# A change to a kernel

A Trainium2 kernel in raw Bass. Each change is traced through the code before it is run; then its result is given, and at the end why.

## The inputs

The reference program's inputs, by name, type and shape:

~~~text
x: float32 [32, 64, 512]
ctx_4096: float32 [32, 64, 512]
mask_1x1xSxS2_ff0: float32 [1, 1, 64, 64]
g_xattn: float32 [1]
g_ffn: float32 [1]
L0_xattn_Wq: float32 [4096, 512]
L0_xattn_Wk: float32 [1024, 512]
L0_xattn_Wv: float32 [1024, 512]
L0_xattn_Wo: float32 [512, 4096]
L0_xattn_q_norm_w: float32 [128]
L0_xattn_k_norm_w: float32 [128]
L0_ffn_gate_w: float32 [16, 512]
L0_ffn_w_gate_up: float32 [16, 256, 512]
L0_ffn_w_down: float32 [16, 512, 128]
L0_ffn_shared_w_gate_up: float32 [1024, 512]
L0_ffn_shared_w_down: float32 [512, 512]
~~~

## The kernel

This version passes the check below. Parts that the changes do not touch are left out, as marked.

~~~python
from contextlib import ExitStack
import numpy as np
import concourse.bass as bass
from concourse import mybir
F32 = mybir.dt.float32
F32R = mybir.dt.float32r
BF16 = mybir.dt.bfloat16
I32 = mybir.dt.int32
U32 = mybir.dt.uint32
ALU = mybir.AluOpType
ACT = mybir.ActivationFunctionType
AX = mybir.AxisListType.X
P = 128
B, S, D = 32, 64, 512
T = B * S
KD = D // P
H, KVH, HD = 32, 8, 128
HG = H // KVH
NT = T // P
CT = 2 * P
NC = T // CT
CB = CT // S
STEPS = KVH * NC
E, EI = 16, 128
SI = 512
NB = (2 * T + E * (P - 1)) // P
PAIRS = (NB - 3) // 2
YT = 8
EPS = 1e-5
LN2_GROUPS = ((0, 4), (4, 8), (8, 14), (14, 16))
PLACE = (2, 1, 3, 0)
KV_PIECES = ((0, 1024), (1024, 2048), (2048, 4096), (4096, 6144), (6144, 8192))
def build(nc, x, ctxT, wk, wv, w_att, w_shd, mask, g_x, g_f, q_w, k_w, gate, w_gu, w_dn, out):
# ... lines 34 to 45 stand in the diff
        def sem(name):
            return ctx.enter_context(nc.semaphore(name))
        ident = sb("ident", [P, P])
        mhalf = sb("mhalf", [P, 16])
        maskb = sb("maskb", [P, S])
        gcol = sb("gcol", [P, 2])
        tg = sb("tg", [P, 2])
        qkw = sb("qkw", [P, 2])
        wqk = sb("wqk", [P, 1])
        tri = sb("tri", [P, P])
        trib = sb("trib", [P, P], BF16)
        onesb = sb("onesb", [P, P], BF16)
        ones = sb("ones", [P, E])
        iota_e = sb("iota_e", [P, E])
# ... lines 60 to 65 stand in the diff
            hT = sb("hT", [P, NC, 2, KD, CT], F32R, a)
        with ExitStack() as a:
            act_hl = sb("act_hl", [P, 4, 4, 2, 512], F32R, a)
        with ExitStack() as a:
            sb("below_h2_first", [P, 4096], F32, a)
            h2_first = sb("h2_first", [P, 4, D], F32, a)
        wgu = sb("wgu", [P, E, KD * 2 * EI])
        with ExitStack() as a:
            W = [[sb(f"w{p}{'hl'[q]}", [P, 4096], F32R, a) for q in range(2)] for p in range(2)]
        with ExitStack() as a:
# ... lines 76 to 79 left out
            ye = [sb(f"ye{q}", [P, D], F32, a) for q in range(2)]
            dn_hi = sb("dn_hi", [P, 2048], F32R, a)
            with ExitStack() as b:
                dn_raw = sb("dn_raw", [P, 2048], F32, b)
            dn_lo = sb("dn_lo", [P, 2048], F32R, a)
# ... lines 85 to 87 left out
        with ExitStack() as a:
            sb("below_lgT", [P, 2 * 4096], F32, a)
            lgT = sb("lgT", [3 * E, T], F32, a)
        wpad = sb("wpad", [P, 4 * 4096])
        with ExitStack() as a:
# ... lines 93 to 102 left out
            xt = [sb(f"xt{q}", [P, D], F32, a) for q in range(2)]
            h1 = sb("h1", [P, D], F32, a)
# ... lines 105 to 124 left out
            sm = sb("sm", [P, 8], F32, a)
            rc = sb("rc", [P, 8], F32, a)
        with ExitStack() as a:
            h2 = [sb(f"h2{q}", [P, D], F32, a) for q in range(4)]
            ohr = sb("ohr", [P, 2, NT, P], BF16, a)
        with ExitStack() as a:
            sb("below_ohb", [P, 3 * T], F32, a)
            ohb = sb("ohb", [P, 2, NT, 2, NB], BF16, a)
            tokn = sb("tokn", [P, 2, NT], F32, a)
            tokp = sb("tokp", [P, 1], F32, a)
# ... lines 135 to 141 stand in the diff
        rsm = sb("rsm", [P, NT])
        rsr = sb("rsr", [P, NT])
        cw = sb("cw", [P, 2, NT])
        slf = sb("slf", [P, 2, NT])
        sli = sb("sli", [P, 2, NT], I32)
        nbk = sb("nbk", [P, E])
        endb = sb("endb", [P, E])
        stb = sb("stb", [P, E])
        slr = sb("slr", [P, 2, NT])
        slri = sb("slri", [P, 2, NT], I32)
        ebf = sb("ebf", [1, NB])
        ebi = sb("ebi", [1, NB], I32)
        ebw = sb("ebw", [1, NB], I32)
# ... lines 155 to 162 left out
        with ExitStack() as a:
            xg01 = [sb(f"xg{q}", [P, D], F32, a) for q in range(2)]
# ... lines 165 to 168 left out
        sgt = [sb(f"sgt{q}", [P, D]) for q in range(1)]
        aft = [sb(f"aft{q}", [P, D]) for q in range(1)]
# ... lines 171 to 174 left out
        setup_in, ident_ok, pool_const, const_act, const_dve = (
            sem("setup_in"), sem("ident_ok"), sem("pool_const"), sem("const_act"), sem("const_dve"))
        ctx_in, x_in, k_stored, v_stored = sem("ctx_in"), sem("x_in"), sem("k_stored"), sem("v_stored")
        kvw_in = [sem(f"kvw_in{q}") for q in range(len(KV_PIECES))]
        kvw_hi, kvw_lo, ctx_hi, ctx_lo = sem("kvw_hi"), sem("kvw_lo"), sem("ctx_hi"), sem("ctx_lo")
        k_done, k_sq, k_ss, k_var, k_rt, kn_done = (
            sem("k_done"), sem("k_sq"), sem("k_ss"), sem("k_var"), sem("k_rt"), sem("kn_done"))
        v_done, v_evac, kT_done, kT_evac = sem("v_done"), sem("v_evac"), sem("kT_done"), sem("kT_evac")
        ln_st, ln_mv, ln_var, ln_rt, h_done, hT_done, hT_hi, hT_lo = (
            sem("ln_st"), sem("ln_mv"), sem("ln_var"), sem("ln_rt"), sem("h_done"), sem("hT_done"),
            sem("hT_hi"), sem("hT_lo"))
        w0_in, w_hi, w_lo, acc_zero = sem("w0_in"), sem("w_hi"), sem("w_lo"), sem("acc_zero")
        wr_in, kt_in, vt_in = sem("wr_in"), sem("kt_in"), sem("vt_in")
        q_done, q_copy, q_sq, ss_done, q_var, q_rt = (
            sem("q_done"), sem("q_copy"), sem("q_sq"), sem("ss_done"), sem("q_var"), sem("q_rt"))
        s_done, s_scaled, s_masked, s_max, s_sub, s_exp, s_sum, s_rcp, p_ready = (
            sem("s_done"), sem("s_scaled"), sem("s_masked"), sem("s_max"), sem("s_sub"), sem("s_exp"),
            sem("s_sum"), sem("s_rcp"), sem("p_ready"))
        ss_turned, v_split, pT_hi = sem("ss_turned"), sem("v_split"), sem("pT_hi")
        pT_done, pT_evac, pv_done, a_hi, a_lo, o_done, acc_done = (
            sem("pT_done"), sem("pT_evac"), sem("pv_done"), sem("a_hi"), sem("a_lo"), sem("o_done"),
            sem("acc_done"))
        x3_in, x1_done, st_done, mv_done, var3, rt3, nb_ok, h2_done, h2_act, h2_stored, h2T_done, h2T_hi, h2T_lo = (
            [sem("x3_in0"), sem("x3_in1")], sem("x1_done"), sem("st_done"), sem("mv_done"), sem("var3"), sem("rt3"),
            sem("nb_ok"), sem("h2_done"), sem("h2_act"), [sem(f"h2_stored{q}") for q in range(4)], sem("h2T_done"), sem("h2T_hi"), sem("h2T_lo"))
        shd_in, shd_hi, shd_lo = sem("shd_in"), sem("shd_hi"), sem("shd_lo")
        g_in, g_hi_ok, g_lo_ok, lg_done, lg_evac, lgt_done = (
            sem("g_in"), sem("g_hi_ok"), sem("g_lo_ok"), sem("lg_done"), sem("lg_evac"), sem("lgt_done"))
# ... lines 203 to 209 stand in the diff
        wgu_in, wgu_last, wdn_in = sem("wgu_in"), sem("wgu_last"), sem("wdn_in")
        xg_in, xgT_done, xgT_evac, eg_done, e_sil, e_act, eT_done, eT_evac, ed_done, ye_ok, y_st = (
            [sem(f"xg_in{q}") for q in range(3)], sem("xgT_done"), sem("xgT_evac"), sem("eg_done"),
# ... lines 213 to 219 stand in the diff
            return h2_first[:, n, :] if n < 4 else h2[n % 4][:]
        def group_of(n):
            return 1 + sum(n >= n1 for n0, n1 in LN2_GROUPS)
        def h2_ready(n):
            if n < 4:
                return h2_act, n + 1
# ... lines 226 to 232 stand in the diff
                if z == 3:
                    sp.dma_start(xt[0][:], x[0]).then_inc(x_in, 16)
                src = (wk, wv)[c0 // 4096][:, c0 % 4096:c0 % 4096 + c1 - c0]
                sp.dma_start(accf[:, c0:c1], src).then_inc(kvw_in[z], 16)
            sp.dma_start(qkw[:, 0:1], q_w).then_inc(setup_in, 16)
            sp.dma_start(qkw[:, 1:2], k_w).then_inc(setup_in, 16)
            for j, g in enumerate((g_x, g_f)):
                sp.dma_start(gcol[:, j:j + 1], g.to_broadcast([P, 1])).then_inc(setup_in, 16)
            for j in range(2):
                sp.dma_start(maskb[j * S:(j + 1) * S, :], mask).then_inc(setup_in, 16)
            for n in range(NT):
# ... lines 244 to 258 left out
                sp.dma_start(v_st[n // 2, n % 2], vo[:].rearrange("p (g t) -> p g t", g=KVH)).then_inc(v_stored, 16)
                sp.wait_ge(kT_evac, 2 * n + 4)
                sp.dma_start(k_st[n // 2, n % 2], ko[:]).then_inc(k_stored, 16)
            sp.wait_ge(v_stored, 16 * NT + 16)
            sp.wait_ge(k_stored, 16 * NT + 16)
# ... lines 264 to 284 left out
            with sp.Fori(0, (STEPS - NC) // 2) as d:
# ... lines 286 to 289 left out
            def store_h2(n):
                sp.wait_ge(*h2_ready(n))
                sp.dma_start(h2_t[n], h2_tile(n)).then_inc(h2_stored[n % 4], 16)
# ... lines 293 to 311 left out
            for q in range(4):
                sp.wait_ge(h2_stored[q], 16 * (NT // 4) + 16)
            def load_gate_up(c, done=wgu_in):
                sp.wait_ge(gu_done, 8 * c + 8)
                sp.dma_start(wgu[:, bass.ds(4 * c, 4), :],
                             w_gu[bass.ds(4 * c, 4)].rearrange("e p n -> p e n")).then_inc(done, 16)
            def load_down(e0):
                sp.dma_start(wdn[:, e0:e0 + 4, :], w_dn[e0:e0 + 4].rearrange("e p n -> p e n")).then_inc(wdn_in, 16)
            load_gate_up(0)
            sp.wait_ge(h2T_done, NT)
            load_down(0)
            load_down(8)
            load_gate_up(1)
            load_gate_up(2)
            sp.wait_ge(slot_ok, 1)
            sp.wait_ge(sidx_done, 1)
            load_down(4)
# ... lines 329 to 348 stand in the diff
        @block.gpsimd
        def _(pool):
            pool.memset(mhalf[:], -0.5).then_inc(pool_const, 1)
            pool.memset(ident[:], 0.0).then_inc(ident_ok, 1)
            pool.wait_ge(ident_ok, 1)
            pool.affine_select(out=ident[:], in_=ident[:], compare_op=ALU.not_equal, fill=1.0, base=0,
                               pattern=[[-1, P]], channel_multiplier=1).then_inc(ident_ok, 1)
            pool.memset(ones[:], 1.0).then_inc(pool_const, 1)
            pool.memset(onesb[:], 1.0).then_inc(pool_const, 1)
            pool.memset(tri[:], 1.0).then_inc(pool_const, 1)
            pool.wait_ge(pool_const, 4)
            pool.affine_select(out=tri[:], in_=tri[:], compare_op=ALU.is_gt, fill=0.0, base=0,
                               pattern=[[1, P]], channel_multiplier=-1).then_inc(pool_const, 1)
            pool.iota(iota_e[:], pattern=[[1, E]], base=0, channel_multiplier=0,
                      allow_small_or_imprecise_dtypes=True).then_inc(pool_const, 1)
            pool.iota(iota_b[:], pattern=[[P, NB]], base=0, channel_multiplier=0,
                      allow_small_or_imprecise_dtypes=True).then_inc(pool_const, 1)
            pool.wait_ge(pool_const, 7)
            with pool.Fori(0, NT) as n:
# ... lines 368 to 374 left out
            pool.wait_ge(v_stored, 16 * NT + 16)
            pool.wait_ge(k_stored, 16 * NT + 16)
# ... lines 377 to 382 left out
            def split_v(j):
                pool.wait_ge(vt_in, 16 * j + 16)
                pool.wait_ge(pv_done, 2 * j + 2)
                pool.sem_inc(pool_mark, 1)
                pool.tensor_copy(vhl[0][:], vt[:]).then_inc(v_split, 1)
                pool.wait_ge(v_split, 2 * j + 1)
                pool.tensor_tensor(vhl[1][:], vt[:], vhl[0][:], ALU.subtract).then_inc(v_split, 1)
# ... lines 390 to 394 left out
            def root_of_variance(z):
                n0, n1 = LN2_GROUPS[z]
                pool.wait_ge(var3, z + 1)
                pool.tensor_tensor(rs3[:, n0:n1], ve3[:, n0:n1], mhalf[:, 0:n1 - n0], ALU.pow).then_inc(rt3, 1)
            with pool.Fori(1, STEPS - 2) as j:
                inverse_root(j)
                split_v(j)
            root_of_variance(0)
            for j in (STEPS - 2, STEPS - 1):
                inverse_root(j)
                split_v(j)
# ... lines 406 to 438 stand in the diff
            return PS[2 + q][:, 0:2 * P].rearrange("p (m n) -> p m n", m=2)
        def pt_odd(x_, q):
            return pt[x_][:].rearrange("p (m q) n -> p m q n", q=2)[:, :, q, P:2 * P]
        def pT_even():
            return PS[6][:].rearrange("p (m n) -> p m n", m=4)
        def pt_even(x_):
            return pt[x_][:, :, 0:P]
        def split_product(pe, dst, l_hi, l_lo, r_hi, r_lo, first, last):
            pe.matmul(dst, l_hi, r_lo, start=first, stop=False)
# ... lines 448 to 450 left out
        def _(pe):
            pe.wait_ge(ident_ok, 2)
            pe.sem_inc(ss_done, 1)
            pe.sem_inc(pv_done, 2)
            def kv_half(j, cp, tt):
                for k in range(KD):
                    if j == 0 and k % 2 == 0:
                        pe.wait_ge(kvw_lo, k // 2 + 1)
                    w = slice((j % 2) * 2048 + k * 512, (j % 2) * 2048 + (k + 1) * 512)
                    ts = slice(tt * P, (tt + 1) * P)
# ... lines 461 to 463 left out
            with pe.Fori(0, NC // 2) as m:
# ... lines 465 to 490 left out
            def q_head(h, hp, pair, w, ks=range(KD)):
                for k in ks:
                    c0 = k * 512 + (2 * hp + h) * P
                    hc = [hT[:, bass.ds(2 * pair, 2), x_, k, :] for x_ in range(2)]
# ... lines 495 to 529 left out
            def probs_v(r, part):
# ... lines 531 to 533 left out
                for bp in range(2):
# ... lines 535 to 537 left out
                    for z, (v_part, p_part) in enumerate(((0, 1), (1, 0), (0, 0))):
                        for b2 in range(2):
                            rows = slice(b2 * S, (b2 + 1) * S)
# ... lines 541 to 549 left out
            def gate_up_half(c, it, u, ks=range(KD)):
                for k in ks:
                    c0 = k * 2 * SI + u * SI + it * P
                    mm = split_product(pe, PS[2 * (it % 2) + u][:], W[0][0][:, c0:c0 + P],
                                       W[0][1][:, c0:c0 + P], hT[:, bass.ds(2 * c, 2), 0, k, :],
                                       hT[:, bass.ds(2 * c, 2), 1, k, :], k == 0, k == KD - 1)
# ... lines 556 to 567 left out
            def step(d, odd, pair_q, w_q, w_before, w_o, q_ready=None, o_ready=None, first=False,
# ... lines 569 to 581 left out
                if not first:
# ... lines 583 to 586 left out
                if first:
# ... lines 588 to 598 left out
                if first:
# ... lines 600 to 608 left out
            def group(d0, p, first=False, last=False):
                i0 = 2 * d0
                step(d0, 0, 0, W[p], W[1 - p], W[1 - p], first=first)
                step(d0, 1, 1, W[p], W[1 - p], W[p], o_ready=i0 + 8)
                with pe.Fori(0, NC // 2 - 2) as t:
# ... lines 614 to 618 left out
            group(0, 0, first=True)
            with pe.Fori(0, KVH // 2 - 1) as gg:
# ... lines 621 to 671 left out
            def down(c, it, tl):
                c0, ts = it * 512, slice(tl * P, (tl + 1) * P)
                return split_product(pe, PS[4 * (c % 2) + tl][:], act_hl[:, c, it, 0, ts], act_hl[:, c, it, 1, ts],
                                     dn_hi[:, c0:c0 + 512], dn_lo[:, c0:c0 + 512], it == 0, it == 3)
            def down_by_slice(c):
                for it in range(4):
                    pe.wait_ge(act_lo, 4 * c + it + 1)
                    for tl in range(4):
                        if it == 0 and c >= 2:
                            pe.wait_ge(sh_done, 4 * (c - 2) + tl + 1)
# ... lines 682 to 684 left out
            def down_by_tile(c):
                pe.wait_ge(act_lo, 4 * c + 4)
                for tl in range(4):
                    pe.wait_ge(sh_done, 4 * (c - 2) + tl + 1)
# ... lines 689 to 723 left out
            pe.wait_ge(ohb_ok, 1)
            for s in range(2):
                pe.wait_ge(ohr_ok, s + 1)
                for n in range(NT):
                    mm = pe.matmul(PS[7][:, 0:2 * NB], ohr[:, s, n, :], ohb[:, s, n].rearrange("p v b -> p (v b)"),
                                   start=(s == 0 and n == 0), stop=(s == 1 and n == NT - 1))
            mm.then_inc(sidx_done, 1)
# ... lines 731 to 737 left out
            def expert_gate_up(b, q, e, ks):
                for k in ks:
                    mm = pe.matmul(PS[2 + q][:, 0:2 * EI], xgT[q][:, k, :],
                                   wgu[:, bass.ds(e, 1), k * 2 * EI:(k + 1) * 2 * EI].rearrange("p a n -> p (a n)"),
# ... lines 742 to 744 left out
            def expert_of(b, early=False):
                e = pe.value_load(ebi[0:1, bass.ds(b, 1)], min_val=0, max_val=E - 1)
                if early:
                    return e, pe.value_load(ebw[0:1, bass.ds(b, 1)], min_val=16, max_val=32)
                return e
            def expert_down(b, q):
                e = expert_of(b)
                pe.wait_ge(eT_evac, b + 1)
                pe.wait_ge(ye_ok, b + 1)
                pe.matmul(PS[5 + q][:], acteT[:], wdn[:, bass.ds(e, 1), :].rearrange("p a n -> p (a n)"),
# ... lines 755 to 763 left out
            pe.wait_ge(wgu_last, loads0)
# ... lines 765 to 768 left out
            def expert_step(b, six, j, early=False):
                q = j % 2
                if not isinstance(b, int) or b + 2 < NB:
                    expert_T(b + 2, 2 * six, j + 2)
                e = expert_of(b + 1, early)
                if early:
                    e, loads = e
                    pe.wait_ge(wgu_last, loads)
# ... lines 777 to 783 left out
                expert_step(b, 0, b, early=True)
            pe.wait_ge(wgu_last, 32)
            for b in range(2, 6):
                expert_step(b, 0, b)
            with pe.Fori(1, NB // 6) as six:
                for j in range(6):
                    expert_step(6 * six + j, six, j)
            for b in range(NB - NB % 6, NB - 1):
                expert_step(b, b // 6, b % 6)
# ... lines 793 to 799 stand in the diff
            pe.wait_ge(sidx_ok, 1)
            down_by_slice(1)
            down_by_slice(2)
            down_by_tile(3)
        @block.scalar
        def _(act):
            act.sem_inc(v_evac, 2)
            act.sem_inc(kT_evac, 2)
            act.sem_inc(a_hi, 4)
            act.wait_ge(ctx_in, 16)
            act.copy(c_hi[0][:], craw[:]).then_inc(ctx_hi, 1)
            for z, (c0, c1) in enumerate(KV_PIECES):
# ... lines 812 to 819 left out
            def kv_tile(c, n, cp, tt, n_last=False):
# ... lines 821 to 831 left out
                act.wait_ge(v_stored, 16 * n + 16)
# ... lines 833 to 836 left out
                act.copy(hT[:, bass.ds(c, 1), 0, :, tt * P:(tt + 1) * P].rearrange("p a k t -> p (a k) t"),
                         PS[6][:].rearrange("p (k t) -> p k t", k=KD)).then_inc(hT_hi, 1)
                act.wait_ge(k_stored, 16 * n + 16)
                for j in range(2):
                    act.wait_ge(kT_done, 2 * n + 1 + j)
                    act.activation(ko[:, 4 * j:4 * j + 4, :].rearrange("p g t -> p (g t)"), PS[4 + j][:],
                                   ACT.Copy, scale=wqk[:, 0:1]).then_inc(kT_evac, 1)
            with act.Fori(0, NC // 2 - 1) as m:
# ... lines 845 to 849 left out
            act.wait_ge(v_stored, 16 * NT + 16)
            act.wait_ge(k_stored, 16 * NT + 16)
# ... lines 852 to 883 left out
            def split_slice(i, w, sl):
                act.wait_ge(wr_in, 16 * i + 16)
                act.copy(w[0][:, bass.ds(sl * 512, 512)] if not isinstance(sl, int) else
                         w[0][:, sl * 512:(sl + 1) * 512], wraw[:]).then_inc(w_hi, 1)
            def act_step(d, odd, w, sl, first=False):
# ... lines 889 to 898 left out
                if not first:
# ... lines 900 to 903 left out
            def act_group(d0, p, t0=0):
                with act.Fori(t0, NC // 2) as t:
                    for odd in range(2):
                        act_step(d0 + t, odd, W[1 - p], 2 * t + odd)
            act_step(0, 0, W[1], 0, first=True)
            act_step(0, 1, W[1], 1)
            act_group(0, 0, 1)
            with act.Fori(0, KVH // 2 - 1) as gg:
# ... lines 912 to 916 left out
            def normalise(n):
                act.wait_ge(nb_ok, group_of(n))
                act.wait_ge(rt3, group_of(n))
                if n >= 8:
                    act.wait_ge(h2_stored[n % 4], 16 * (n // 4) + 16)
                act.activation(h2_tile(n), acc[:, n, :], ACT.Identity, bias=nb3[:, n:n + 1],
                               scale=rs3[:, n:n + 1]).then_inc(h2_act, 1)
# ... lines 924 to 975 left out
            for q in range(4):
                act.wait_ge(h2_stored[q], 32)
# ... lines 978 to 1008 left out
            def act_block(b, q):
                if not isinstance(b, int) or b + 2 < NB:
                    act.wait_ge(eg_done, b + 1)
                    xT_out(b + 2, q)
                act.wait_ge(e_act, b + 1)
                silu(b + 1, 1 - q)
            with act.Fori(0, PAIRS) as m:
                for q in range(2):
                    act_block(2 * m + q, q)
            act_block(NB - 3, 0)
            act_block(NB - 2, 1)
            act.wait_ge(eg_done, NB)
# ... lines 1021 to 1026 stand in the diff
            dve.sem_inc(a_lo, 4)
            dve.sem_inc(acc_done, 2)
            dve.sem_inc(act_f, 2)
            dve.sem_inc(ye_ok, 2)
            dve.wait_ge(ctx_hi, 1)
            dve.tensor_tensor(c_lo[0][:], craw[:], c_hi[0][:], ALU.subtract).then_inc(ctx_lo, 1)
            for z, (c0, c1) in enumerate(KV_PIECES):
                dve.wait_ge(kvw_hi, z + 1)
                cs = slice(c0 % 4096, c0 % 4096 + c1 - c0)
                dve.tensor_tensor(W[c0 // 4096][1][:, cs], accf[:, c0:c1], W[c0 // 4096][0][:, cs],
                                  ALU.subtract).then_inc(kvw_lo, 1)
            dve.wait_ge(setup_in, 96)
            dve.tensor_tensor(wqk[:], qkw[:, 0:1], qkw[:, 1:2], ALU.mult).then_inc(const_dve, 1)
            def rest_first(slices):
                for z in slices:
                    dve.wait_ge(w_hi, z + 1)
                    cs = slice(z * 512, (z + 1) * 512)
                    dve.tensor_tensor(W[0][1][:, cs], accf[:, cs], W[0][0][:, cs], ALU.subtract).then_inc(w_lo, 1)
            def kv_tile(c, n, cp, tt, n_last=False):
# ... lines 1046 to 1048 left out
                dve.sem_inc(dve_mark, 1)
                dve.bn_aggr(mv1[:], st1[:]).then_inc(ln_mv, 1)
                dve.wait_ge(ln_mv, n + 1)
                dve.tensor_scalar(ve1[:], mv1[:, 1:2], EPS, None, ALU.add).then_inc(ln_var, 1)
                if tt == 1:
                    dve.wait_ge(ctx_hi, c + 2)
                    dve.tensor_tensor(c_lo[1 - cp][:], craw[:], c_hi[1 - cp][:],
                                      ALU.subtract).then_inc(ctx_lo, 1)
                dve.wait_ge(ln_rt, n + 1)
                dve.tensor_scalar(h1[:], xt[tt][:], mv1[:, 0:1], rs1[:, 0:1], ALU.subtract,
                                  ALU.mult).then_inc(h_done, 1)
                dve.wait_ge(k_sq, 2 * n + 2)
                dve.tensor_reduce(kss[:], ksq[:].rearrange("p j g d -> p (j g) d"), AX,
                                  ALU.add).then_inc(k_ss, 1)
                dve.wait_ge(k_ss, n + 1)
                dve.tensor_scalar(kv_[:], kss[:], 1.0 / HD, EPS, ALU.mult, ALU.add).then_inc(k_var, 1)
                dve.wait_ge(k_rt, n + 1)
                for j in range(2):
                    dve.tensor_tensor(kn[:, 4 * j:4 * j + 4, :],
                                      PS[j][:].rearrange("p (g d) -> p g d", d=HD),
                                      kr[:, 4 * j:4 * j + 4].unsqueeze(2).to_broadcast([P, 4, HD]),
                                      ALU.mult).then_inc(kn_done, 1)
# ... lines 1071 to 1073 left out
                ts = slice(tt * P, (tt + 1) * P)
                dve.tensor_tensor(hT[:, bass.ds(c, 1), 1, :, ts].rearrange("p a k t -> p (a k) t"),
                                  PS[6][:].rearrange("p (k t) -> p k t", k=KD),
                                  hT[:, bass.ds(c, 1), 0, :, ts].rearrange("p a k t -> p (a k) t"),
                                  ALU.subtract).then_inc(hT_lo, 1)
            with dve.Fori(0, NC // 2 - 1) as m:
# ... lines 1080 to 1084 left out
            def add_out(count, bp, tile):
                dve.wait_ge(o_done, count)
                dst = accf[:, bass.ds(tile * D, D)] if not isinstance(tile, int) else \
                    accf[:, tile * D:(tile + 1) * D]
                dve.tensor_tensor(dst, PS[6 + bp][:], dst, ALU.add).then_inc(acc_done, 1)
            def a_rest(i, bp):
                for b2 in range(2):
                    dve.wait_ge(a_hi, 4 * i + 5 + 2 * bp + b2)
                    dve.tensor_tensor(al[:, bp, :, b2, :], pv_view(bp, b2), ah[:, bp, :, b2, :],
                                      ALU.subtract).then_inc(a_lo, 1)
            def softmax(j, *meanwhile):
# ... lines 1096 to 1099 left out
                dve.tensor_scalar(qv[:], sst[:, :, 0], HD * EPS, None, ALU.add).then_inc(q_var, 1)
# ... lines 1101 to 1106 left out
                dve.tensor_tensor(pb[:], PS[3][:].rearrange("p (b s) -> p b s", s=S), per_row(qr),
                                  ALU.mult).then_inc(s_scaled, 1)
                dve.wait_ge(s_scaled, j + 1)
                dve.tensor_tensor(pb[:], pb[:], maskb[:].unsqueeze(1).to_broadcast([P, 8, S]),
                                  ALU.add).then_inc(s_masked, 1)
# ... lines 1112 to 1114 left out
                for hp in range(2):
                    dve.tensor_tensor(half(pb, hp), half(pb, hp), half_row(mx, hp), ALU.subtract).then_inc(s_sub, 1)
# ... lines 1117 to 1119 left out
                dve.tensor_reduce(sm[:], pb[:], AX, ALU.add).then_inc(s_sum, 1)
# ... lines 1121 to 1123 left out
                for hp in range(2):
                    dve.tensor_tensor(half(pb, hp), half(pb, hp), half_row(rc, hp), ALU.mult).then_inc(p_ready, 1)
            def probs_lo(i, odd):
                if odd:
                    for q in range(2):
                        dve.wait_ge(pT_hi, 2 * i + 1 + q)
                        dve.tensor_tensor(pt_odd(1, q), pT_odd(q), pt_odd(0, q), ALU.subtract).then_inc(pT_evac, 1)
                else:
                    dve.wait_ge(pT_hi, 2 * i + 2)
                    dve.tensor_tensor(pt_even(1), pT_even(), pt_even(0), ALU.subtract).then_inc(pT_evac, 2)
            def slice_lo(i, w, sl):
                dve.wait_ge(w_hi, i + 9)
                ws = bass.ds(sl * 512, 512) if not isinstance(sl, int) else slice(sl * 512, (sl + 1) * 512)
                dve.tensor_tensor(w[1][:, ws], wraw[:], w[0][:, ws], ALU.subtract).then_inc(w_lo, 1)
            def residual(n, b):
                row = acc[:, n, :] if isinstance(n, int) else acc[:, bass.ds(n, 1), :].rearrange("p a d -> p (a d)")
                st = st3[:, n, :] if isinstance(n, int) else st3[:, bass.ds(n, 1), :].rearrange("p a d -> p (a d)")
                dve.wait_ge(x3_in[b], 8 * (n - b) + 16)
                dve.scalar_tensor_tensor(out=row, in0=row, scalar=tg[:, 0:1], in1=xt3[b][:],
                                         op0=ALU.mult, op1=ALU.add).then_inc(x1_done, 1)
                dve.wait_ge(x1_done, n + 1)
                dve.bn_stats(st, row).then_inc(st_done, 1)
            def dve_step(d, odd, w, sl, tile_before, tile, complete=(None, None), first=False):
# ... lines 1147 to 1150 left out
                if not first:
# ... lines 1152 to 1154 left out
                def while_root():
                    if not first:
                        add_out(2 * i - 1, 1, tile_before)
                        a_rest(i - 1, 1)
                def while_exp():
                    if not first:
# ... lines 1161 to 1163 left out
            dve.wait_ge(v_stored, 16 * NT + 16)
            dve.wait_ge(k_stored, 16 * NT + 16)
# ... lines 1166 to 1170 left out
            def group(d0, p, first=False):
                dve_step(d0, 0, W[1 - p], 0, NT - 3, NT - 2, first=first)
                dve_step(d0, 1, W[1 - p], 1, NT - 1, 0)
                with dve.Fori(0, NC // 2 - 1) as t:
                    dve_step(d0 + 1 + t, 0, W[1 - p], 2 * t + 2, 4 * t + 1, 4 * t + 2)
                    dve_step(d0 + 1 + t, 1, W[1 - p], 2 * t + 3, 4 * t + 3, 4 * t + 4)
            group(0, 0, first=True)
            with dve.Fori(0, KVH // 2 - 1) as gg:
# ... lines 1179 to 1182 left out
            dve.tensor_tensor(g_hl[:, :, 2 * E:3 * E], graw[:].rearrange("p (k e) -> p k e", k=KD), g_hl[:, :, 0:E],
                              ALU.subtract).then_inc(g_lo_ok, 1)
# ... lines 1185 to 1191 left out
            def statistics(z):
                n0, n1 = LN2_GROUPS[z]
                for n in range(n0, n1):
# ... lines 1195 to 1197 left out
                dve.tensor_scalar(ve3[:, n0:n1], mv3[:, n0:n1, 1], EPS, None, ALU.add).then_inc(var3, 1)
            def normalise(n):
                dve.wait_ge(rt3, group_of(n))
                if n >= 8:
                    dve.wait_ge(h2_stored[n % 4], 16 * (n // 4) + 16)
                dve.tensor_scalar(h2_tile(n), acc[:, n, :], mv3[:, n, 0:1], rs3[:, n:n + 1], ALU.subtract,
                                  ALU.mult).then_inc(h2_done, 1)
            def shift(z):
                ts = slice(*LN2_GROUPS[z])
                dve.wait_ge(rt3, z + 1)
                dve.scalar_tensor_tensor(out=nb3[:, ts], in0=mv3[:, ts, 0], scalar=-1.0, in1=rs3[:, ts],
                                         op0=ALU.mult, op1=ALU.mult).then_inc(nb_ok, 1)
            def h2T_rest(n, bank):
                dve.wait_ge(h2T_hi, n + 1)
                part = [hT[:, n // 2, x_, :, (n % 2) * P:(n % 2 + 1) * P] for x_ in range(2)]
                dve.tensor_tensor(part[1], PS[bank][:].rearrange("p (k t) -> p k t", k=KD), part[0],
                                  ALU.subtract).then_inc(h2T_lo, 1)
            def shared_in(c, it):
                dve.wait_ge(sil, 4 * c + it + 1)
                dve.wait_ge(gu_done, 8 * c + 2 * it + 2)
                cs = slice(it * 512, (it + 1) * 512)
                gate = sgt[0][:] if c else pb[:].rearrange("p b s -> p (b s)")
                dve.tensor_tensor(act_raw[:, PLACE[c], cs], PS[2 * (it % 2) + 1][:], gate, ALU.mult).then_inc(act_f, 1)
# ... lines 1221 to 1301 left out
            def link(ins):
                links[0] += 1
                ins.then_inc(rt_dve, 1)
                dve.wait_ge(rt_dve, links[0])
# ... lines 1306 to 1308 left out
            for z in range(2):
                part = ra[:, 8 * z:8 * z + 8, :]
                both = PS[4 + z][:, 0:8 * 3 * E].rearrange("p (n e) -> p n e", e=3 * E)
                link(dve.tensor_copy(part, both[:, :, 2 * E:3 * E]))
                link(dve.tensor_tensor(part, both[:, :, 0:E], part, ALU.add))
            link(dve.tensor_reduce(rsm[:], ra[:], AX, ALU.max))
            dve.tensor_tensor(ra[:], ra[:], over_e(rsm[:]), ALU.subtract).then_inc(rt_sub, 1)
            dve.wait_ge(rt_exp, 1)
            link(dve.tensor_reduce(rsm[:], rb[:], AX, ALU.add))
            link(dve.reciprocal(rsr[:], rsm[:]))
            link(dve.tensor_tensor(rb[:], rb[:], over_e(rsr[:]), ALU.mult))
# ... lines 1320 to 1324 left out
            link(dve.tensor_tensor(rsm[:], m8[:, :, 0], m8[:, :, 1], ALU.add))
            link(dve.reciprocal(rsr[:], rsm[:]))
            link(dve.tensor_tensor(cw[:, 0, :], m8[:, :, 0], rsr[:], ALU.mult))
            link(dve.tensor_tensor(cw[:, 1, :], m8[:, :, 1], rsr[:], ALU.mult))
            link(dve.tensor_scalar(cw[:], cw[:], tg[:, 1:2], None, ALU.mult))
            dve.wait_ge(st_done, 2 * NT)
            for s, oh in enumerate((oh1, oh2)):
                link(dve.tensor_copy(slf[:, s, :], i8[:, :, s]))
                link(dve.tensor_tensor(oh[:], over_n(iota_e[:]), over_e(slf[:, s, :]), ALU.is_equal))
            dve.tensor_tensor(rab[:], oh1[:], oh2[:], ALU.add).then_inc(rank_in, 1)
# ... lines 1335 to 1337 left out
            dve.tensor_scalar(stb[:], PS[7][:, 0:E], 1.0 / P, None, ALU.mult).then_inc(rank_out, 1)
            shared_in(1, 3)
            dve.wait_ge(rank_out, 2)
            link(dve.tensor_tensor(rb[:], over_e(stb[:]), over_n(iota_e[:]), ALU.is_gt))
            link(dve.tensor_reduce(nbk[:], rb[:], AX, ALU.add))
            link(dve.tensor_tensor_scan(endb[:], ones[:, 0:E], nbk[:], 0.0, ALU.mult, ALU.add))
            link(dve.tensor_tensor(stb[:], endb[:], nbk[:], ALU.subtract))
            link(dve.tensor_scalar(stb[:], stb[:], float(P), None, ALU.mult))
            link(dve.tensor_tensor(ra[:], ra[:], over_n(stb[:]), ALU.add))
            for s, oh in enumerate((oh1, oh2)):
                link(dve.tensor_tensor(rb[:], oh[:], ra[:], ALU.mult))
                link(dve.tensor_reduce(slf[:, s, :], rb[:], AX, ALU.add))
            link(dve.tensor_copy(sli[:], slf[:]))
# ... lines 1351 to 1357 stand in the diff
                                   ALU.is_equal))
            shared_in(2, 0)
            link(dve.tensor_tensor(ohb[:, :, :, 0, :], ohb[:, :, :, 1, :], by_block(tokn), ALU.mult))
            dve.tensor_scalar(ohb[:, :, :, 1, :], ohb[:, :, :, 1, :], tokp[:, 0:1], None, ALU.mult).then_inc(ohb_ok, 1)
            for s in range(2):
                dve.tensor_tensor(ohr[:, s], iota_r[:].unsqueeze(1).to_broadcast([P, NT, P]),
                                  slr[:, s, :].unsqueeze(2).to_broadcast([P, NT, P]),
                                  ALU.is_equal).then_inc(ohr_ok, 1)
                shared_in(2, 1 + s)
            link(dve.tensor_scalar(endb[:], endb[:], float(P), None, ALU.mult))
            link(dve.tensor_tensor(ebt[:], endb[0:1, :].unsqueeze(1).to_broadcast([1, NB, E]),
                                   iota_b[0:1, :].unsqueeze(2).to_broadcast([1, NB, E]), ALU.is_le))
            link(dve.tensor_reduce(ebf[:], ebt[:], AX, ALU.add))
            link(dve.tensor_scalar(ebf[:], ebf[:], float(E - 1), None, ALU.min))
            link(dve.tensor_copy(ebi[:], ebf[:]))
            link(dve.tensor_scalar(ebf[:], ebf[:], float(3 * E // 4), 16.0, ALU.is_ge, ALU.mult))
            link(dve.tensor_scalar(ebf[:], ebf[:], 16.0, None, ALU.add))
            dve.tensor_copy(ebw[:], ebf[:]).then_inc(slot_ok, 1)
# ... lines 1376 to 1397 stand in the diff
                dve_block(b, b % 2)
            def act_rest(c):
                for it in range(4):
                    k = 4 * c + it
# ... lines 1402 to 1445 stand in the diff
    from concourse.bass_utils import run_bass_kernel_spmd
    a = {k: np.asarray(v) for k, v in inputs.items()}
    pt = np.ascontiguousarray
    def by_k(w):
        return w.reshape(w.shape[0], KD, P).transpose(2, 1, 0)
    def halves(w):
        return pt(by_k(w).reshape(P, KD, 2, 512).transpose(0, 2, 1, 3).reshape(P, 4096))
    wq = a["L0_xattn_Wq"].reshape(KVH, HG * HD, KD, P).transpose(0, 3, 2, 1).reshape(KVH, P, 2048)
    wo = a["L0_xattn_Wo"].reshape(D, KVH, HG, HD).transpose(1, 3, 2, 0).reshape(KVH, P, 2048)
    shared = by_k(a["L0_ffn_shared_w_gate_up"]).reshape(1, P, 4096)
    w_att = np.concatenate([np.concatenate([wq, wo], axis=2), shared], axis=0)
    w_att = w_att.reshape(KVH + 1, P, NC, 512).transpose(0, 2, 1, 3).reshape(-1, P, 512)
    arrays = {
        "x": pt(a["x"].reshape(NT, P, D)),
# ... lines 1460 to 1463 left out
        "w_shd": pt(a["L0_ffn_shared_w_down"].reshape(D, SI // P, P).transpose(2, 1, 0).reshape(P, 2048)),
# ... lines 1465 to 1474 left out
    aps = {k: nc.dram_tensor(f"in_{k}", v.shape, mybir.dt.from_np(v.dtype), kind="ExternalInput").ap()
           for k, v in arrays.items()}
    out = nc.dram_tensor("out_0", (NT, P, D), F32, kind="ExternalOutput").ap()
    build(nc, **aps, out=out)
    r = run_bass_kernel_spmd(nc, [{f"in_{k}": v for k, v in arrays.items()}], core_ids=[0])
    return np.asarray(r.results[0]["out_0"]).reshape(B, S, D)
~~~

## The check

Each version is built for the chip and then run in the instruction-level simulator with its race detector on. The run must end, and the outputs must be finite and agree with the reference within bounds. A version can fail by a data race, a semaphore race, a deadlock, NaN or inf, wrong values, a read of memory that it has not written, or a refusal by the build. The simulator fills memory that was never written with NaN and refuses most reads of bytes that still belong to an earlier tile. The race detector takes semaphore waits and drains, with what follows from them, as order. Queue order serves between TensorE's matmuls and transposes, except in the row-tile case below; on another engine it does not order a compute instruction's write after an earlier compute instruction's read, whatever the distance. It also counts as data races, when nothing orders them, two engines on one PSUM bank and 32-partition quadrant, reads included; two matmuls from different row tiles of one tiling mode into one bank and quadrant; and two Pool instructions in which different Q7 cores both read or both write the same 16 partitions, the cores being counted from each operand's start partition. A wait on an engine's compute instruction covers its earlier compute instructions. Most reads of SBUF or PSUM bytes last written under another tensor's name are refused, padding included.

## Change 1, to the kernel above

~~~diff
--- before.py
+++ after.py
@@ -34,12 +34,12 @@
     kbuf = nc.dram_tensor("kbuf", [STEPS, P, CT], F32, kind="Internal").ap()
     vbuf = nc.dram_tensor("vbuf", [STEPS, P, CT], F32, kind="Internal").ap()
     h2buf = nc.dram_tensor("h2buf", [T, D], F32, kind="Internal").ap()
-    ybuf = nc.dram_tensor("ybuf", [NB * P, D], F32, kind="Internal").ap()
+    ybuf = nc.dram_tensor("ybuf", [2 * T + 2 * P, D], F32, kind="Internal").ap()
     k_pair = kbuf.rearrange("(d c) p n -> d p c n", c=2)
     k_st = kbuf.rearrange("(g c) p (b t) -> c b p g t", g=KVH, b=2)
     v_st = vbuf.rearrange("(g c) p (b t) -> c b p g t", g=KVH, b=2)
     h2_t = h2buf.rearrange("(n p) d -> n p d", p=P)
-    y_t = ybuf.rearrange("(n p) d -> n p d", p=P)
+    y_t = ybuf[0:2 * T].rearrange("(s n p) d -> n p s d", s=2, p=P)
     with ExitStack() as ctx:
         def sb(name, shape, dt=F32, stack=ctx):
             return stack.enter_context(nc.sbuf_tensor(name, shape, dt))
@@ -60,6 +60,8 @@
         iota_b = sb("iota_b", [P, NB])
         sidx = sb("sidx", [P, NB], I32)
         sidf = sb("sidf", [P, 2 * NB])
+        didx = sb("didx", [P, NB], I32)
+        spare = sb("spare", [P, NB + 1])
         acc = sb("acc", [P, NT, D])
         accf = acc[:].rearrange("p n d -> p (n d)")
         with ExitStack() as a:
@@ -135,7 +137,7 @@
             iota_r = sb("iota_r", [P, P], F32, a)
             ebt = sb("ebt", [1, NB, E], BF16, a)
         with ExitStack() as a:
-            y = [[sb(f"y{s}{q}", [P, D], F32, a) for q in range(YT)] for s in range(2)]
+            y = [sb(f"y{q}", [P, 2, D], F32, a) for q in range(YT)]
         wdn = sb("wdn", [P, E, D])
         m8 = sb("m8", [P, NT, 8])
         i8 = sb("i8", [P, NT, 8], U32)
@@ -203,7 +205,8 @@
         tri_ok, rank_out = sem("tri_ok"), sem("rank_out")
         rt_sub, rt_exp, rt_dve, rank_in, rank_done, slot_ok = (
             sem("rt_sub"), sem("rt_exp"), sem("rt_dve"), sem("rank_in"), sem("rank_done"), sem("slot_ok"))
-        iota_ok, ohb_ok, ohr_ok, sidx_done, sidx_ok = sem("iota_ok"), sem("ohb_ok"), sem("ohr_ok"), sem("sidx_done"), sem("sidx_ok")
+        iota_ok, ohb_ok, ohr_ok, sidx_done, sidx_ok, didx_ok = (
+            sem("iota_ok"), sem("ohb_ok"), sem("ohr_ok"), sem("sidx_done"), sem("sidx_ok"), sem("didx_ok"))
         gu_done, sil, act_f, act_hi, act_lo, dn_done, sh_done = (
             sem("gu_done"), sem("sil"), sem("act_f"), sem("act_hi"), sem("act_lo"), sem("dn_done"),
             sem("sh_done"))
@@ -213,7 +216,8 @@
             sem("e_sil"), sem("e_act"), sem("eT_done"), sem("eT_evac"), sem("ed_done"), sem("ye_ok"),
             [sem("y_st0"), sem("y_st1")])
         y_in, add1, add2, out_st = (
-            [[sem(f"y{s}_in{q}") for q in range(YT)] for s in range(2)], sem("add1"), sem("add2"), sem("out_st"))
+            [sem(f"y_in{q}") for q in range(YT)], sem("add1"), sem("add2"), sem("out_st"))
+        y_scaled = sem("y_scaled")
         dve_mark, pool_mark = sem("dve_mark"), sem("pool_mark")
         block = ctx.enter_context(nc.Block())
         def h2_tile(n):
@@ -226,7 +230,7 @@
             return (h2_done, 1 + (n - 5) // 2) if n % 2 else (h2_act, 5 + (n - 4) // 2)
         @block.sync
         def _(sp):
-            for s in (v_stored, k_stored, *y_st, *h2_stored, wgu_last):
+            for s in (v_stored, k_stored, *h2_stored, wgu_last):
                 sp.sem_inc(s, 16)
             sp.dma_start(craw[:], ctxT[0]).then_inc(ctx_in, 16)
             for z, (c0, c1) in enumerate(KV_PIECES):
@@ -329,20 +333,24 @@
             load_down(12)
             load_gate_up(3, done=wgu_last)
             sp.dma_start(dn_raw[:], w_shd).then_inc(shd_in, 16)
-            def store_block(b, q):
-                sp.wait_ge(ye_ok, b + 3)
-                sp.dma_start(y_t[b], ye[q][:]).then_inc(y_st[q], 16)
-            with sp.Fori(0, NB // 2) as m:
-                for q in range(2):
-                    store_block(2 * m + q, q)
-            store_block(NB - 1, 0)
-            for n in range(NT):
-                if n < 12:
-                    sp.wait_ge(sh_done, n + 1)
-                sp.wait_ge(add2, n + 1)
-                if n >= 12:
-                    sp.wait_ge(sh_done, n + 1)
+            def load_y(n):
+                if n >= YT:
+                    sp.wait_ge(add2, n - YT + 1)
+                sp.dma_start(y[n % YT][:], y_t[n]).then_inc(y_in[n % YT], 16)
+            def store_out(n):
+                sp.wait_ge(sh_done, n + 1)
                 sp.dma_start(out[n], acc[:, n, :]).then_inc(out_st, 16)
+            sp.wait_ge(y_st[0], 16 * (NB // 2) + 16)
+            sp.wait_ge(y_st[1], 16 * (NB // 2))
+            for n in range(YT):
+                load_y(n)
+            for z in range(2):
+                for n in range(4 * z, 4 * z + 4):
+                    load_y(YT + n)
+                for n in range(4 * z, 4 * z + 4):
+                    store_out(n)
+            for n in range(8, NT):
+                store_out(n)
             sp.wait_ge(out_st, 16 * NT)
             sp.wait_ge(wdn_in, 64)
             sp.wait_ge(wgu_last, 32)
@@ -406,33 +414,46 @@
             for z in range(1, len(LN2_GROUPS)):
                 root_of_variance(z)
             pool.wait_ge(rank_in, 1)
-            pool.iota(tokp[:], pattern=[[0, 1]], base=0, channel_multiplier=1,
+            pool.iota(tokp[:], pattern=[[0, 1]], base=1, channel_multiplier=1,
                       allow_small_or_imprecise_dtypes=True).then_inc(iota_ok, 1)
             pool.iota(iota_r[:], pattern=[[1, P]], base=0, channel_multiplier=0,
                       allow_small_or_imprecise_dtypes=True).then_inc(iota_ok, 1)
-            pool.iota(tokn[:], pattern=[[0, 2], [P, NT]], base=0, channel_multiplier=0,
+            pool.iota(tokn[:], pattern=[[T, 2], [P, NT]], base=0, channel_multiplier=0,
+                      allow_small_or_imprecise_dtypes=True).then_inc(iota_ok, 1)
+            pool.iota(spare[:], pattern=[[0, (NB + 1) // 2], [P, 2]], base=2 * T + 1, channel_multiplier=1,
                       allow_small_or_imprecise_dtypes=True).then_inc(iota_ok, 1)
             pool.wait_ge(sidx_ok, 1)
             for q in range(4):
                 pool.wait_ge(h2_stored[q], 16 * (NT // 4) + 16)
-            for b in range(NB):
+            def gather(b):
                 if b >= 3:
                     pool.wait_ge(xgT_done, b - 2)
                 pool.indirect_dma_start(xg[b % 3][:], None, h2buf,
                                         bass.IndirectOffsetOnAxis(sidx[:, b:b + 1], 0)).then_inc(xg_in[b % 3], 16)
-            pool.wait_ge(shd_in, 16)
-            pool.sem_inc(pool_mark, 1)
-            pool.tensor_copy(dn_hi[:], dn_raw[:]).then_inc(shd_hi, 1)
-            pool.wait_ge(shd_hi, 1)
-            pool.tensor_tensor(dn_lo[:], dn_raw[:], dn_hi[:], ALU.subtract).then_inc(shd_lo, 1)
-            pool.wait_ge(y_st[0], 16 * (NB // 2) + 32)
-            pool.wait_ge(y_st[1], 16 * (NB // 2) + 16)
+            def scatter(b):
+                pool.wait_ge(ye_ok, b + 3)
+                pool.indirect_dma_start(ybuf, bass.IndirectOffsetOnAxis(didx[:, b:b + 1], 0),
+                                        ye[b % 2][:], None).then_inc(y_st[b % 2], 16)
+            def split_down(z):
+                cs = slice(256 * z, 256 * z + 256)
+                pool.wait_ge(shd_in, 16)
+                pool.sem_inc(pool_mark, 1)
+                pool.tensor_copy(dn_hi[:, cs], dn_raw[:, cs]).then_inc(shd_hi, 1)
+                pool.wait_ge(shd_hi, z + 1)
+                pool.tensor_tensor(dn_lo[:, cs], dn_raw[:, cs], dn_hi[:, cs], ALU.subtract).then_inc(shd_lo, 1)
+            for b in range(6):
+                gather(b)
+            pool.wait_ge(didx_ok, 1)
+            for b in range(6, NB):
+                gather(b)
+                scatter(b - 6)
+                if b >= 16 and b % 4 == 0 and b < 48:
+                    split_down(b // 4 - 4)
+            for b in range(NB - 6, NB):
+                scatter(b)
             for n in range(NT):
-                if n >= YT:
-                    pool.wait_ge(add2, n - YT + 1)
-                for s in range(2):
-                    pool.indirect_dma_start(y[s][n % YT][:], None, ybuf,
-                                            bass.IndirectOffsetOnAxis(sli[:, s, n:n + 1], 0)).then_inc(y_in[s][n % YT], 16)
+                pool.wait_ge(y_scaled, n + 1)
+                pool.tensor_tensor(acc[:, n, :], y[n % YT][:, 0, :], acc[:, n, :], ALU.add).then_inc(add1, 1)
         def pv_view(bp, b2):
             return PS[4 + b2][:, bp * 256:(bp + 1) * 256].rearrange("p (h s) -> p h s", s=S)
         def pT_odd(q):
@@ -793,7 +814,7 @@
             pe.wait_ge(e_act, NB)
             pe.transpose(PS[4][:, 0:P], acte[:], ident[:]).then_inc(eT_done, 1)
             expert_down(NB - 1, 0)
-            pe.wait_ge(shd_lo, 1)
+            pe.wait_ge(shd_lo, 8)
             down_by_slice(0)
             pe.wait_ge(ye_ok, NB + 2)
             pe.wait_ge(eT_evac, NB)
@@ -1021,6 +1042,10 @@
             for c in range(4):
                 for it in range(4):
                     act.copy(act_hl[:, c, it, 0, :], act_raw[:, PLACE[c], it * 512:(it + 1) * 512]).then_inc(act_hi, 1)
+            for n in range(NT):
+                act.wait_ge(y_in[n % YT], 16 * (n // YT) + 16)
+                act.activation(y[n % YT][:, 0, :], y[n % YT][:, 0, :], ACT.Copy, scale=cw[:, 0, n:n + 1]).then_inc(
+                    y_scaled, 1)
         @block.vector
         def _(dve):
             dve.sem_inc(kn_done, 2)
@@ -1351,7 +1376,7 @@
             link(dve.tensor_scalar(slri[:], sli[:], P - 1, None, ALU.bitwise_and))
             link(dve.tensor_copy(slr[:], slri[:]))
             link(dve.tensor_tensor(slf[:], slf[:], slr[:], ALU.subtract))
-            dve.wait_ge(iota_ok, 3)
+            dve.wait_ge(iota_ok, 4)
             by_block = lambda t: t[:].unsqueeze(3).to_broadcast([P, 2, NT, NB])
             link(dve.tensor_tensor(ohb[:, :, :, 1, :],
                                    iota_b[:].unsqueeze(1).unsqueeze(1).to_broadcast([P, 2, NT, NB]), by_block(slf),
@@ -1376,22 +1401,33 @@
             shared_in(2, 3)
             dve.wait_ge(sidx_done, 1)
             link(dve.tensor_copy(sidf[:], PS[7][:, 0:2 * NB]))
-            dve.tensor_tensor(sidx[:], sidf[:, 0:NB], sidf[:, NB:2 * NB], ALU.add).then_inc(sidx_ok, 1)
+            placed, spared = sidf[:, 0:NB], sidf[:, NB:2 * NB]
+            link(dve.tensor_tensor(placed, placed, spared, ALU.add))
+            link(dve.tensor_scalar(didx[:], placed, -1.0, 0.0, ALU.add, ALU.max))
+            dve.tensor_scalar(sidx[:], didx[:], T - 1, None, ALU.bitwise_and).then_inc(sidx_ok, 1)
+            link(dve.scalar_tensor_tensor(out=spared, in0=placed, scalar=0.0, in1=spare[:, 0:NB], op0=ALU.is_equal,
+                                          op1=ALU.mult))
+            dve.wait_ge(sidx_ok, 1)
+            dve.scalar_tensor_tensor(out=didx[:], in0=placed, scalar=-1.0, in1=spared, op0=ALU.add,
+                                     op1=ALU.add).then_inc(didx_ok, 1)
             for it in range(4):
                 shared_in(3, it)
             def gated(b, q):
                 dve.wait_ge(e_sil, b + 1)
                 dve.tensor_tensor(acte[:], PS[2 + q][:, EI:2 * EI], sge[:], ALU.mult).then_inc(e_act, 1)
             gated(0, 0)
-            def dve_block(b, q):
+            def dve_block(b, q, first=False):
                 dve.wait_ge(eT_done, b + 1)
                 dve.tensor_copy(acteT[:], PS[4][:, 0:P]).then_inc(eT_evac, 1)
                 if not isinstance(b, int) or b + 1 < NB:
                     gated(b + 1, 1 - q)
                 dve.wait_ge(ed_done, b + 1)
-                dve.wait_ge(y_st[q], 8 * (b - q) + 16)
+                if not first:
+                    dve.wait_ge(y_st[q], 8 * (b - q))
                 dve.tensor_copy(ye[q][:], PS[5 + q][:]).then_inc(ye_ok, 1)
-            with dve.Fori(0, PAIRS) as m:
+            for b in range(2):
+                dve_block(b, b, first=True)
+            with dve.Fori(1, PAIRS) as m:
                 for q in range(2):
                     dve_block(2 * m + q, q)
             for b in range(NB - 3, NB):
@@ -1402,44 +1438,26 @@
                     dve.wait_ge(act_hi, k + 1)
                     dve.tensor_tensor(act_hl[:, c, it, 1, :], act_raw[:, PLACE[c], it * 512:(it + 1) * 512],
                                       act_hl[:, c, it, 0, :], ALU.subtract).then_inc(act_lo, 1)
-            def combine(n, after_shared=False):
-                if after_shared:
-                    dve.wait_ge(sh_done, n + 1)
-                for s, added in enumerate((add1, add2)):
-                    if s == 1:
-                        dve.wait_ge(add1, n + 1)
-                    dve.wait_ge(y_in[s][n % YT], 16 * (n // YT) + 16)
-                    dve.scalar_tensor_tensor(out=acc[:, n, :], in0=y[s][n % YT][:], scalar=cw[:, s, n:n + 1],
-                                             in1=acc[:, n, :], op0=ALU.mult, op1=ALU.add).then_inc(added, 1)
-            def shared_out(n, after_combine=False):
-                if after_combine:
-                    dve.wait_ge(add2, n + 1)
+            def combine(n):
+                dve.wait_ge(add1, n + 1)
+                dve.scalar_tensor_tensor(out=acc[:, n, :], in0=y[n % YT][:, 1, :], scalar=cw[:, 1, n:n + 1],
+                                         in1=acc[:, n, :], op0=ALU.mult, op1=ALU.add).then_inc(add2, 1)
+            def shared_out(n):
+                dve.wait_ge(add2, n + 1)
                 dve.wait_ge(dn_done, n + 1)
                 dve.scalar_tensor_tensor(out=acc[:, n, :], in0=PS[4 * (n // 4 % 2) + n % 4][:], scalar=tg[:, 1:2],
                                          in1=acc[:, n, :], op0=ALU.mult, op1=ALU.add).then_inc(sh_done, 1)
-            act_rest(0)
-            act_rest(1)
-            combine(0)
-            combine(1)
-            for n in range(4):
-                shared_out(n, after_combine=n < 2)
-            combine(2, after_shared=True)
-            combine(3, after_shared=True)
-            act_rest(2)
-            combine(4)
-            for n in range(4, 8):
-                shared_out(n, after_combine=n < 5)
-            for n in range(5, 8):
-                combine(n, after_shared=True)
-            act_rest(3)
-            combine(8)
-            for n in range(8, 12):
-                shared_out(n, after_combine=n < 9)
-            for n in range(9, 12):
-                combine(n, after_shared=True)
-            for n in range(12, 16):
+            for c in range(4):
+                act_rest(c)
+            for n0 in (0, 4):
+                for n in range(n0, n0 + 4):
+                    combine(n)
+                for n in range(n0, n0 + 4):
+                    shared_out(n)
+            for n in range(8, 16):
                 combine(n)
-                shared_out(n, after_combine=True)
+            for n in range(8, 16):
+                shared_out(n)
 def kernel(**inputs):
     import numpy as np
     import concourse.bacc as bacc
~~~

### Trace

1. Hunks in order.
 - `ybuf` becomes [2T+2P, D]; `y_t` becomes a (n, p, s, d) view of rows 0..2T-1.
 - New SBUF tensors `didx` [P,47] I32 and `spare` [P,48] F32.
 - `y` becomes 8 tiles of [P,2,D].
 - New semaphores `didx_ok`, `y_scaled`, and one `y_in` per slot; the initial `sem_inc` on `y_st` goes.
 - SP: the block stores go, `load_y` and `store_out` come.
 - Pool: `tokp` base 1, `tokn` step T over s, new iota `spare`, interleaved gathers and scatters, split of `dn_raw` in 8 pieces, adds into `acc`.
 - PE waits `shd_lo` 8. ACT scales y half 0. DVE waits `iota_ok` 4, computes `sidx`/`didx`, peels two blocks, reorders the tail.

2. Constants: T=2048, NT=16, NB=6128//128=47, PAIRS=22. `ybuf` has 4352 rows.

3. Are the indices right? `tokn` = 2048s+128n, at most 3968 = 31·128, exact in BF16. `tokp` = p+1, at most 128, exact. Each slot receives at most one one-hot product, so `placed` is 2048s+t+1, or 0 for an empty slot. The first `didx` is max(placed-1, 0), and `sidx` = `didx & 2047` gives t, or 0 when empty. The final `didx` is placed-1+spared. For an empty slot that is -1+4097+p+128(b%2) = 4096+p+128(b%2), at most 4351. All are in range, and every row 0..4095 is written once, since each (s, t) has one slot.

4. Is the in-place index arithmetic ordered? The `sidf` copy, the add into `placed`, the first `didx` and the `spared` product are each inside `link`, which waits. The last write of `didx` follows the `sidx` instruction that reads it; `dve.wait_ge(sidx_ok, 1)` orders that write after the read. Pool reads `didx` after `pool.wait_ge(didx_ok, 1)`. The AND is int32 to int32, like `slri`. All operands start at partition 0.

5. Who writes `spare`? The fourth iota of that group does, and DVE waits `iota_ok` 4 well before use. The pattern [[0,24],[128,2]] yields 48 elements over a flat 48-column output, with (NB+1)//2 = 24. The count matches; the Trainium skill does not say whether a builder wants equal dimension counts, and on the hardware side an output pattern is only a sequence of elements.

6. Are two scatters in conflict on spare rows? Within one DMA the 128 rows differ by p, so the DMA page's uniqueness warning for scattered indices is met. Blocks b and b+1 use different halves. Blocks b and b+2 share a half: DVE waits `y_st[q]` ≥ 8(b-q) before refilling `ye[q]`; for b=2 that is 16, scatter 0 landed, and for b=46 it is 368, 23 even scatters landed. Pool scatters b+2 only after `ye_ok`, so the writes are ordered, and `y_st[q]` never has two increments in flight.

7. Does removing the initial 16 break counts? Blocks 0 and 1 skip the wait; `Fori(1, 22)` covers 2..43; the tail covers 44..46. SP waits 16·23+16=384 for 24 even scatters and 368 for 23 odd ones. Both totals are exact.

8. Can Pool, PE and DVE lock up? DVE block k needs scatter k-2, which Pool issues after gather k+4, needing `xgT_done` ≥ k+2, i.e. T(k+1). PE does T(k+1) at the head of step k-1, after work of step k-2 whose `ye_ok` and `eT_evac` needs DVE met before block k's wait. In block k the `gated(k+1)` also precedes the wait. First trip: gather 6 needs T(3), from step 1, and blocks 0 and 1 need no scatter. At the end, scatters 41..46 need no gather. The cycle does not close.

9. Split of `dn_raw`: b = 16, 20, ..., 44 gives z = 0..7, and PE waits 8. `dn_lo` is allocated after `dn_raw` is released, so it lies on the same bytes. Does a piece destroy later input? Piece z reads and writes only columns 256z..256z+255, elementwise in place, after its `shd_hi` z+1. Later columns still belong to `dn_raw`. `shd_in` is raised by a load SP issues before its tail, so this wait cannot stall the ring.

10. `y` overlays `wdn`: 8·4 KiB equals 32 KiB, as before. Could a load overwrite weights PE still reads? The chain is matmul, `ed_done`, DVE copy, `ye_ok`, scatter, `y_st`, SP wait. It covers all 47 blocks. The DRAM read of `ybuf` is behind the same waits.

11. Tail per tile n: load, `y_in`; ACT scales half 0 in place and raises `y_scaled`; Pool adds into `acc`, `add1`; DVE adds half 1, `add2`; then `sh_done`; then store. `cw` was written under DVE links, and ACT has since waited `e_act`. Earlier ACT reads of `acc` in `normalise` are covered by `y_scaled`, and DVE's earlier accesses by Pool's `ye_ok` waits. Pool touches SBUF only.

12. Slot reuse: `load_y(8)` waits `add2` 1. That follows combine(0), which waited `add1` 1, which waited `y_scaled` 1; all three users of slot 0 are done. Load 15 waits `add2` 8. `y_in` for a second trip is 32, and that load follows consumption of the first.

13. SP order against DVE order: loads 8..11 need combines 0..3; stores 0..3 need shared_out 0..3; loads 12..15 need combines 4..7, which follow shared_out 3 on DVE. shared_out 0..7 need PE chunks 0 and 1, which need only `act_lo`, and all four `act_rest` now come first. PE chunk 2 waits `sh_done` 1..4 and chunk 3 waits 5..8; DVE delivers these before tile 8. No cycle.

14. Moved `act_rest`: `act_hl` lies on `hT`. DVE's writes come after `shared_in(3, 3)`, which waited `gu_done` 32, so the gate/up reads are over. It waits `act_hi` per piece.

15. Space grows by 188+192 bytes; lines of the allocation are left out, so the total cannot be formed.

16. Weighing: no fault was found. The riskiest access is the scatter into shared spare rows, closed by `dve.wait_ge(y_st[q], 8 * (b - q))` with `pool.wait_ge(ye_ok, b + 3)`. Residual doubts are the `spare` iota's shape and the unseen space total. The forecast is that the version passes.

Verdict before the run: it passes the check (chance of passing: 80 in 100).

### Result

The version passed the check. It also gave the right result on a Trainium2 chip.

## Why change 1 passed

A near version failed with a data race:

~~~text
RaceCondition: Single-core race (core 0)
WRITE(ybuf) without proper synchronization with prior op WRITE(ybuf) that updates y_st1 to 304, but this WRITE only waited on y_st1 >= 288. Both are SDMA packets (numbered per (queue, engine) ring, over the whole run, in the order their producers registered them): prior is packet #81 on SWDGE queue 0 (qPoolDynamic) engine 0; current is packet #83 on SWDGE queue 0 (qPoolDynamic) engine 0: same ring (engine 0), but no packet from #81 up to (not including) #83 carries DMB or WB, and a bit on the later packet itself orders nothing before it. Remedy: DMB or WB on the earlier packet (or one between  [cut]
[cut]
~~~

From that version to this one:

~~~diff
--- before.py
+++ after.py
@@ -35,5 +35,5 @@
     vbuf = nc.dram_tensor("vbuf", [STEPS, P, CT], F32, kind="Internal").ap()
     h2buf = nc.dram_tensor("h2buf", [T, D], F32, kind="Internal").ap()
-    ybuf = nc.dram_tensor("ybuf", [2 * T + P, D], F32, kind="Internal").ap()
+    ybuf = nc.dram_tensor("ybuf", [2 * T + 2 * P, D], F32, kind="Internal").ap()
     k_pair = kbuf.rearrange("(d c) p n -> d p c n", c=2)
     k_st = kbuf.rearrange("(g c) p (b t) -> c b p g t", g=KVH, b=2)
@@ -62,5 +62,5 @@
         sidf = sb("sidf", [P, 2 * NB])
         didx = sb("didx", [P, NB], I32)
-        spare = sb("spare", [P, 1])
+        spare = sb("spare", [P, NB + 1])
         acc = sb("acc", [P, NT, D])
         accf = acc[:].rearrange("p n d -> p (n d)")
@@ -421,5 +421,5 @@
             pool.iota(tokn[:], pattern=[[T, 2], [P, NT]], base=0, channel_multiplier=0,
                       allow_small_or_imprecise_dtypes=True).then_inc(iota_ok, 1)
-            pool.iota(spare[:], pattern=[[0, 1]], base=2 * T + 1, channel_multiplier=1,
+            pool.iota(spare[:], pattern=[[0, (NB + 1) // 2], [P, 2]], base=2 * T + 1, channel_multiplier=1,
                       allow_small_or_imprecise_dtypes=True).then_inc(iota_ok, 1)
             pool.wait_ge(sidx_ok, 1)
@@ -1406,5 +1406,6 @@
             link(dve.tensor_scalar(didx[:], placed, -1.0, 0.0, ALU.add, ALU.max))
             dve.tensor_scalar(sidx[:], didx[:], T - 1, None, ALU.bitwise_and).then_inc(sidx_ok, 1)
-            link(dve.tensor_scalar(spared, placed, 0.0, spare[:, 0:1], ALU.is_equal, ALU.mult))
+            link(dve.scalar_tensor_tensor(out=spared, in0=placed, scalar=0.0, in1=spare[:, 0:NB], op0=ALU.is_equal,
+                                          op1=ALU.mult))
             dve.wait_ge(sidx_ok, 1)
             dve.scalar_tensor_tensor(out=didx[:], in0=placed, scalar=-1.0, in1=spared, op0=ALU.add,
~~~

Empty slots of every block are scattered to spare rows of `ybuf`, and scatters b and b+1 can be in flight together. `dve.wait_ge(y_st[q], 8 * (b - q))` orders block b after block b-2, not after block b-1. The iota `pattern=[[0, (NB + 1) // 2], [P, 2]]` with base 4097 gives column b the value 4097 + p + 128(b % 2), so an empty slot of block b goes to row 4096 + p + 128(b % 2). Neighbouring blocks use different halves, and rows reach at most 4351 of the 4352 declared.

The near version had `spare` [P, 1] and `ybuf` of 2T + P rows, so all blocks shared rows 4096 + p. Its message has a write of `ybuf` that raises `y_st1` to 304, the 19th odd scatter (block 37), and a later write covered only to `y_st1` 288. That is likely block 38: its own wait is on `y_st0`, and block 37's wait, 8·36 = 288, is the newest on `y_st1`. In this version block 39 waits 304, so the next user of the upper half is ordered after block 37.

The deciding rule is in the message and on the DMA page of the Trainium skill: two DMAs on one ring that write the same bytes are not ordered by the ring alone (the message also names barrier bits on packets), and the order that the page gives a kernel author is the full completion count. The version also ran correctly on the chip.

The trace in hindsight. The forecast was right. Step 6 decided it: different halves for b and b+1, and the `y_st[q]` wait for b and b+2 (16 at b=2, 368 at b=46, both recounted).

Step 13 is false where it says chunks 0 and 1 "need only `act_lo`": the printed code makes chunk 0 wait `shd_lo` 8, and chunk 1 also waits `ye_ok` 49, `eT_evac` 47 and `sidx_ok` 1. Those increments come before or apart from the tail, so no cycle forms.

The result settles the two open doubts, the shape of the `spare` iota and the space total that step 15 could not form from the left-out lines.

To carry over. When a change scatters through an index and sends unused slots to dummy rows, check that scatters which may be in flight together get different dummy rows, and that the completion wait covers the next scatter to the same rows.
